# A change to a kernel

A Trainium2 kernel in raw Bass. Each change is traced through the code before it is run; then its result is given, and at the end why.

## The inputs

From the reference program:

~~~python
kernel_name = 'mk_gnn_resnorm_d4_gnn_r8_02c6bc'
~~~

The reference program's inputs, by name, type and shape:

~~~text
x: float32 [6250, 48]
src: int32 [200000]
dst: int32 [200000]
edge_attr_40: float32 [200000, 40]
edge_weight: float32 [200000]
node_type_119: int32 [6250]
node_vec: float32 [6250]
L0_gnn_w_rel1: float32 [48, 48]
L0_gnn_w_root1: float32 [48, 48]
L0_gnn_b1: float32 [48]
L0_gnn_w_rel2: float32 [48, 48]
L0_gnn_w_root2: float32 [48, 48]
L0_gnn_b2: float32 [48]
L3_gnn_W1: float32 [48, 40]
L3_gnn_b1: float32 [48]
L3_gnn_W2: float32 [48, 48]
L3_gnn_b2: float32 [48]
L3_gnn_emb: float32 [119, 32]
L3_gnn_adaptW: float32 [32, 32]
L3_gnn_gamma: float32 [48]
L3_gnn_beta: float32 [48]
~~~

## The kernel

This version passes the check below. Parts that the changes do not touch are left out, as marked.

~~~python
import concourse.bass as bass
from concourse import mybir
from contextlib import ExitStack, contextmanager
F32 = mybir.dt.float32
I32 = mybir.dt.int32
BF16 = mybir.dt.bfloat16
ALU = mybir.AluOpType
ACT = mybir.ActivationFunctionType
AX = mybir.AxisListType.X
ds = bass.ds
N_NODES, D = 6250, 48
N_EDGES = 200000
R, G, NEL = 40, 32, 119
P = 128
TILES = -(-N_NODES // P)
LAST = N_NODES - (TILES - 1) * P
PAD_NODE = TILES * P - 1
D1 = D + 1
BT = 7
BLOCKS = TILES // BT
HALF = BT * P // 2
HALVES = 2 * BLOCKS
CH = 7
CHUNKS = TILES // CH
ROW = TILES * HALF
MAT = HALVES * P * ROW
UNIT = 64
UPH = HALF // UNIT
GRP = 8
EC = 1568
GROUPS = EC // GRP
UNR = 4
QP, QG = 112, 14
QROW = QG * P
E_PAD = EC * P
EXP_BIT = 0x40000000
ADDR_MASK = 0x03FFFFFF
MAT_ROWS = MAT + GRP * P
ACC_ROWS = TILES * P + P
K_L1, A_L1 = 5, 0.8
K_L2, A_L2 = 10, 0.1
PASSES = 2 + K_L1 + K_L2
BG_PASSES = 7
BG_GRP = GROUPS // (BG_PASSES * BLOCKS)
BG_BLOCKS = BG_PASSES * BLOCKS
EPS = 1e-5
CUTOFF = 6.0
PI = 3.141592653589793
SMALL, SHRINK = 2.0 ** 50, 2.0 ** -70
SCAT = 16 * GROUPS
assert BLOCKS * BT == TILES and CHUNKS * CH == TILES and BG_GRP * BG_PASSES * BLOCKS == GROUPS
WORK = BG_GRP * GRP * D1 + 4 * GRP * G + 2 * GRP + GRP * G + 2 * GRP * P
assert UPH * UNIT == HALF and QP * QROW == E_PAD and MAT_ROWS < EXP_BIT >> 4
class Steps:
    def __init__(self, eng, sem):
        self.eng, self.sem, self.base, self.n = eng, sem, 0, 0
    def done(self, ins):
        ins.then_inc(self.sem, 1)
        self.n += 1
        self.eng.wait_ge(self.sem, self.base + self.n)
    @contextmanager
    def loop(self, end, per):
        base, n = self.base, self.n
        with self.eng.Fori(0, end) as i:
            self.base, self.n = base + n + i * per, 0
            yield i
            assert self.n == per, (self.n, per)
        self.base, self.n = base, n + end * per
def gnn_kernel(nc, x, src, dst, edge_attr, edge_weight, node_type, node_vec,
# ... lines 70 to 72 left out
    with ctx:
        def sb(name, shape, dt=F32):
            return ctx.enter_context(nc.sbuf_tensor(name, shape, dt))
        def pb(name):
            return ctx.enter_context(nc.psum_tensor(name, [P, 512], F32))
        def sem(name):
            return ctx.enter_context(nc.semaphore(name))
        def scratch(name, shape, dt=F32):
            if debug and name in debug:
                return debug[name]
            return nc.dram_tensor(name, shape, dt).ap()
        C_d = scratch("C_d", [MAT_ROWS, 1])
        W_d = scratch("W_d", [MAT_ROWS, 1])
# ... lines 86 to 90 left out
        ea_d = scratch("ea_d", [E_PAD, R])
# ... lines 92 to 99 left out
        X = sb("X", [P, TILES, D])
        B = sb("B", [P, TILES, D])
        TMP = sb("TMP", [P, TILES, D])
        ST = sb("ST", [P, 2 * HALF])
# ... lines 104 to 113 left out
        before = sb("before", [P, P], BF16)
# ... lines 115 to 123 left out
        EA = sb("EA", [P, BG_GRP, GRP, R])
# ... lines 125 to 129 left out
        need = sb("need", [1, GROUPS], I32)
# ... lines 131 to 135 left out
        IS = [sb(f"IS{u}", [P, GRP], I32) for u in range(UNR)]
        JS = [sb(f"JS{u}", [P, GRP], I32) for u in range(2)]
        VS = [sb(f"VS{u}", [P, GRP]) for u in range(UNR)]
# ... lines 139 to 146 left out
        at = 0
        def carve(words, dt=F32, of=None, rows=P):
            nonlocal at
            v = (work if of is None else of)[0:rows, at:at + words]
            at += words
            return v if dt == F32 else v.bitcast(dt)
        rng = carve(2 * QG, rows=QP).rearrange("p (k g) -> p k g", k=2)
        rngw = carve(8 * GRP, rows=GROUPS // 2).rearrange("p (k h c) -> p k h c", k=2, h=2)
        ov = carve(4 * GRP * GRP, rows=GROUPS // 2).rearrange("p (k a b) -> p k a b", k=2, a=GRP)
        pairs = carve(2 * GRP * GRP, rows=GROUPS // 2).rearrange("p (a b) -> p a b", a=GRP)
        need2 = carve(2, I32, rows=GROUPS // 2)
        meet = carve(2, rows=GROUPS // 2)
        prior_i = carve(2, I32, rows=GROUPS // 2)
        prior = carve(2, rows=GROUPS // 2)
        lane = carve(1, I32)
        zi = carve(TILES, I32)
        emb_t = carve(G, rows=NEL)
        embT = carve(NEL, rows=G)
        aW = carve(G, rows=G)
        aWT = carve(G, rows=G)
        e2 = carve(G, rows=NEL)
        W1_t = carve(R, rows=D)
        W2_t = carve(D, rows=D)
        assert at <= WORK
        stab = B[:, :, :].rearrange("p t d -> p (t d)")[:, 0:TILES * G].rearrange("p (t g) -> p t g", g=G)
        dtab = Fb[1][:, :, :].rearrange("p t d -> p (t d)")[:, 0:TILES * (G + 1)].rearrange("p (t g) -> p t g", g=G + 1)
        RT = work[0:D1, 0:BT * P]
        at = 0
        CO = carve(BG_GRP * GRP * D1).rearrange("p (q c k) -> p q c k", q=BG_GRP, c=GRP)
        GS = [carve(GRP * G).rearrange("p (c g) -> p c g", c=GRP) for _ in range(2)]
        GD = [carve(GRP * (G + 1)).rearrange("p (c g) -> p c g", c=GRP) for _ in range(2)]
        prod = carve(GRP * G).rearrange("p (c g) -> p c g", c=GRP)
        eaT = carve(GRP * P, rows=R)
        S1 = carve(GRP * P, rows=D1)
        assert at <= WORK, at
        bank = [pb(f"bank{i}") for i in range(4)]
        pair = [ctx.enter_context(nc.psum_tensor(f"pair{i}", [P, 1024], F32)) for i in range(2)]
# ... lines 184 to 188 left out
        def piece(k, as_int=False):
            return (slot_i if as_int else slot_f)[0:QP, k * QROW:(k + 1) * QROW]
        DI, SI, EW, DF, SF, TI, PI_, UF, LO, HB_, AD, KEY = range(12)
# ... lines 192 to 204 left out
        CF = [carve(GRP * D1, of=slots).rearrange("p (c k) -> p c k", c=GRP) for _ in range(2)]
        HG = [carve(GRP * D1, of=slots).rearrange("p (c k) -> p c k", c=GRP) for _ in range(2)]
        MSG = [carve(GRP * D1, of=slots).rearrange("p (c k) -> p c k", c=GRP) for _ in range(2)]
        SC = [carve(GRP * D1, of=slots).rearrange("p (c k) -> p c k", c=GRP) for _ in range(2)]
        SB_ = [carve(GRP * P, of=slots) for _ in range(2)]
        EQ = [carve(GRP * P, of=slots) for _ in range(2)]
        DB = [carve(GRP * P, of=slots) for _ in range(2)]
        PICK = [carve(GRP * P, of=slots) for _ in range(2)]
        HW = [carve(D, of=slots) for _ in range(2)]
        gam = slot_f[:, GRP * TILES * D1:GRP * TILES * D1 + D]
        bet = slot_f[:, GRP * TILES * D1 + D:GRP * TILES * D1 + 2 * D]
        assert at <= CHUNKS * CH * HALF
        accs = [slot_f[:, k * TILES * D1:(k + 1) * TILES * D1].rearrange("p (t k) -> p t k", t=TILES) for k in range(GRP)]
        s_blank = sem("s_blank")
        s_zero = sem("s_zero")
        s_edges = sem("s_edges")
        s_nodes = sem("s_nodes")
        s_w = sem("s_w")
        s_const = sem("s_const")
        s_Czero = sem("s_Czero")
        s_Wzero = sem("s_Wzero")
        s_scr = sem("s_scr")
        s_lists = sem("s_lists")
        s_tr = sem("s_tr")
        s_tr_act = sem("s_tr_act")
        s_tr_dve = sem("s_tr_dve")
        s_keyd = sem("s_keyd")
        s_rng = sem("s_rng")
        s_rngd = sem("s_rngd")
        s_rngb = sem("s_rngb")
        s_need = sem("s_need")
        s_needd = sem("s_needd")
        s_needl = sem("s_needl")
        s_parts = sem("s_parts")
        s_kb = [sem(f"s_kb{u}") for u in range(2)]
        s_cmp = [sem(f"s_cmp{u}") for u in range(2)]
        s_eq = sem("s_eq")
        s_dd = sem("s_dd")
        s_rdy = sem("s_rdy")
        s_sent = sem("s_sent")
        s_arg = sem("s_arg")
        s_sin = sem("s_sin")
        s_idx = sem("s_idx")
        s_sc = [sem(f"s_sc{k}") for k in range(GRP)]
        s_e2 = sem("s_e2")
        s_e2o = sem("s_e2o")
# ... lines 251 to 278 left out
        s_cf = [sem(f"s_cf{u}") for u in range(2)]
        s_hw = [sem(f"s_hw{u}") for u in range(2)]
        s_pick = sem("s_pick")
        s_picked = sem("s_picked")
        s_rows = sem("s_rows")
        s_hg = [sem(f"s_hg{u}") for u in range(2)]
        s_whole = sem("s_whole")
        s_span = sem("s_span")
        s_msg = sem("s_msg")
        s_sm = sem("s_sm")
        s_smo = sem("s_smo")
        s_acc = sem("s_acc")
        s_gb = sem("s_gb")
        s_y = sem("s_y")
        s_pool = sem("s_pool")
        s_dve = sem("s_dve")
        s_out = sem("s_out")
        s_fence = [sem(f"s_fence{n}") for n in range(2)]
        SCRATCH_DMAS = GRP + 2
        ZEROED = 16 * (BLOCKS + 1)
        FIRST_L2 = 2 + K_L1
        def settle(eng, n):
            eng.sem_inc(s_fence[n], 1)
        block = ctx.enter_context(nc.Block())
        PLAN = [(0, 0, "conv1", False, None, 1), (1, 1, "conv2", True, None, 1),
                (2, 0, "l1", False, None, K_L1 // 2), (1 + K_L1, 0, "l1", True, None, 1),
                (FIRST_L2, 1, "l2", False, 0, BG_PASSES // 2),
                (FIRST_L2 + BG_PASSES - 1, 1, "l2", False, BG_PASSES - 1, 1)]
        PLAN += [(p, p % 2, "l2", p == PASSES - 1, None, 1) for p in range(FIRST_L2 + BG_PASSES, PASSES)]
        def beside_block(beside, j):
            return beside * BLOCKS + j
        def beside_groups(beside, j):
            return (beside * BLOCKS + j) * BG_GRP
        def per_block(kind, beside):
            return (kind == "l1") + (0 if beside is None else 4 * BG_GRP)
        @block.sync
        def _(sp):
            for c in range(CHUNKS):
                sp.sem_inc(s_used[c], 1)
            def load_list(t, a):
                sp.dma_start(t[0:QP - 1, :], a[0:(QP - 1) * QROW].rearrange("(q n) -> q n", n=QROW)).then_inc(s_edges, 16)
                sp.dma_start(t[QP - 1:QP, 0:N_EDGES - (QP - 1) * QROW],
                             a[(QP - 1) * QROW:N_EDGES].rearrange("(q n) -> q n", q=1)).then_inc(s_edges, 16)
            def load_nodes(t, a):
                full = (TILES - 1) * P
                if len(a.shape) == 2:
                    sp.dma_start(t[:, 0:TILES - 1, :], a[0:full, :].rearrange("(t p) d -> p t d", p=P)).then_inc(s_nodes, 16)
                    sp.dma_start(t[0:LAST, TILES - 1, :], a[full:N_NODES, :]).then_inc(s_nodes, 16)
                else:
                    sp.dma_start(t[:, 0:TILES - 1], a[0:full].rearrange("(t p) -> p t", p=P),
                                 allow_slow_non_contiguous=True).then_inc(s_nodes, 16)
                    sp.dma_start(t[0:LAST, TILES - 1:TILES], a[full:N_NODES].rearrange("(p o) -> p o", o=1),
                                 allow_slow_non_contiguous=True).then_inc(s_nodes, 16)
            def load_w(t, a):
                sp.dma_start(t, a).then_inc(s_w, 16)
            row = lambda a: a.rearrange("(o n) -> o n", o=1)
            sp.wait_ge(s_blank, 1)
            load_list(piece(DI, True), dst)
# ... lines 337 to 373 left out
            sp.wait_ge(s_needd, 16)
            sp.dma_start(need[0:1, :], need_d.rearrange("(q n) -> q n", q=1)).then_inc(s_needl, 16)
            sp.wait_ge(s_gat, 16 * 2 * TILES)
            sp.wait_ge(s_nodes, 96)
            sp.dma_start(stab_d.rearrange("(t p) g -> p t g", p=P), stab).then_inc(s_tab, 16)
            sp.dma_start(dtab_d.rearrange("(t p) g -> p t g", p=P), dtab).then_inc(s_tab, 16)
# ... lines 380 to 390 left out
            def one_pass(p, parity, kind, last, beside):
                mat = W_d if kind == "l2" else C_d
                halves = mat[0:MAT, :].rearrange("(h p n) o -> h p (n o)", h=HALVES, p=P)
                with sp.Fori(0, BLOCKS) as j:
                    b = p * BLOCKS + j
                    if beside is not None:
                        k = beside * BLOCKS + j
                    def load_ea(q):
                        sp.wait_ge(s_A, k * BG_GRP + q + 1)
                        sp.dma_start(EA[:, q, :, :], ea_d[ds((k * BG_GRP + q) * (GRP * P), GRP * P), :]
                                     .rearrange("(c p) r -> p c r", p=P)).then_inc(s_ea[q], 16)
                    for h in range(2):
# ... lines 403 to 405 left out
                        if beside is not None and h == 1:
                            sp.wait_ge(s_coef, k * BG_GRP + 2)
                            sp.dma_start(coef_d[ds(k, 1), :, :].rearrange("o p n -> (o p) n"),
                                         CO.rearrange("p q c k -> p (q c k)")).then_inc(s_cod, 16)
                        for c in range(CHUNKS):
# ... lines 411 to 413 left out
                            sp.dma_start(slots[:, c * CH * HALF:(c + 1) * CH * HALF],
                                         halves[ds(2 * j + h, 1), :, c * CH * HALF:(c + 1) * CH * HALF].rearrange("o p n -> (o p) n"))\
                                .then_inc(s_load[c], 16)
            sp.wait_ge(s_idx, 1)
            for k in range(GRP):
                sp.wait_ge(s_sc[k], SCAT)
            for p_, par, kind, last, beside, count in PLAN:
                if p_ == FIRST_L2:
                    for k in range(GRP):
                        sp.wait_ge(s_sc[k], 2 * SCAT)
                    sp.wait_ge(s_scr, 16 * SCRATCH_DMAS)
                    sp.wait_ge(s_blank, 2)
                if count == 1:
# ... lines 427 to 439 left out
            with sp.Fori(0, GROUPS // BG_GRP) as i:
                for q in range(BG_GRP):
                    u = q % 2
                    first_node = sp.value_load(base_i[0:1, ds(i * BG_GRP + q, 1)], min_val=0, max_val=(TILES - 1) * P)
                    sp.wait_ge(s_msg, i * BG_GRP + q + 1)
                    sp.dma_start(DB[u], dstf_d[ds((i * BG_GRP + q) * (GRP * P), GRP * P)].partition_broadcast(P)).then_inc(s_cf[u], 16)
                    sp.dma_start(HW[u], h_d[ds(first_node, P), :]).then_inc(s_hw[u], 16)
                    sp.dma_start(CF[u], coef_d[ds(i + 1, 1), :, q * GRP * D1:(q + 1) * GRP * D1]
                                 .rearrange("o p (c k) -> (o p) c k", c=GRP)).then_inc(s_cf[u], 16)
                    sp.dma_start(SB_[u], srcf_d[ds((i * BG_GRP + q) * (GRP * P), GRP * P)].partition_broadcast(P)).then_inc(s_cf[u], 16)
            for k in range(GRP):
                sp.wait_ge(s_sc[k], 3 * SCAT)
            for k in range(GRP):
                sp.dma_start(accs[k], acc_d[k][0:TILES * P, :].rearrange("(t p) k -> p t k", p=P)).then_inc(s_acc, 16)
            sp.dma_start(gam, gamma.partition_broadcast(P)).then_inc(s_gb, 16)
            sp.dma_start(bet, beta.partition_broadcast(P)).then_inc(s_gb, 16)
            sp.wait_ge(s_y, 1)
            full = (TILES - 1) * P
            sp.dma_start(out[0:full, :].rearrange("(t p) d -> p t d", p=P), X[:, 0:TILES - 1, :]).then_inc(s_out, 16)
            sp.dma_start(out[full:N_NODES, :], X[0:LAST, TILES - 1, :]).then_inc(s_out, 16)
            sp.wait_ge(s_out, 32)
            sp.wait_ge(s_Czero, ZEROED)
            sp.wait_ge(s_Wzero, ZEROED)
            sp.wait_ge(s_tab, 32)
            sp.wait_ge(s_hd, 16)
            sp.wait_ge(s_e2d, 16)
        @block.gpsimd
        def _(g):
            st = Steps(g, s_pool)
            st.done(g.memset(ident[:, :], 0.0))
            st.done(g.affine_select(out=ident[:, :], in_=ident[:, :], compare_op=ALU.not_equal, fill=1.0,
                                    base=0, pattern=[[-1, P]], channel_multiplier=1))
            for s in stack:
                st.done(g.memset(s[:, :], 0.0))
                for base in (0, -P // 2):
                    st.done(g.affine_select(out=s[:, :], in_=s[:, :], compare_op=ALU.not_equal, fill=1.0,
                                            base=base, pattern=[[-1, D1]], channel_multiplier=1))
            st.done(g.memset(before[:, :], 1.0))
            st.done(g.affine_select(out=before[:, :], in_=before[:, :], compare_op=ALU.is_gt, fill=0.0,
                                    base=0, pattern=[[1, P]], channel_multiplier=-1))
            st.done(g.memset(ones_bf[:, :], 1.0))
            st.done(g.memset(half_pi[:, :], PI / 2))
            st.done(g.memset(pairs, 1.0))
            pairs4 = pairs.rearrange("p k (j c) -> p k j c", j=2)
            st.done(g.affine_select(out=pairs4, in_=pairs4, compare_op=ALU.not_equal, fill=0.0, base=0,
                                    pattern=[[1, GRP], [0, 2], [-1, GRP]], channel_multiplier=0))
            st.done(g.iota(spare[:, :], pattern=[[P, GRP]], base=MAT, channel_multiplier=1))
            st.done(g.iota(lane, pattern=[[0, 1]], base=TILES * P, channel_multiplier=1))
            st.done(g.iota(prior_i, pattern=[[1, 2]], base=-1, channel_multiplier=2))
            st.done(g.tensor_copy(prior, prior_i))
            g.tensor_copy(lanef[:, :], lane).then_inc(s_const, 1)
            def gather(to, table, index):
                return g.indirect_dma_start(out=to, out_offset=None, in_=table, in_offset=bass.IndirectOffsetOnAxis(ap=index, axis=0))
            g.wait_ge(s_nodes, 96)
            g.wait_ge(s_e2d, 16)
            for t in range(TILES):
                gather(stab[:, t, :], emb[:, :], zi[:, t:t + 1]).then_inc(s_gat, 16)
                gather(dtab[:, t, 0:G], e2_d[:, :], zi[:, t:t + 1]).then_inc(s_gat, 16)
            slot_free, sent, landed_reg = (g.alloc_register(n) for n in ("slot_free", "sent", "landed"))
            def scatter(mat, zeroed, first, prepare, static_wait):
                g.wait_ge(zeroed, ZEROED)
                def send(k, q):
                    g.indirect_dma_start(out=mat[:, :], out_offset=bass.IndirectOffsetOnAxis(ap=IS[q][:, k:k + 1], axis=0),
                                         in_=VS[q][:, k:k + 1], in_offset=None, compute_op=ALU.add).then_inc(s_sc[k], 16)
                for r in range(UNR):
                    prepare(r, r)
                    for k in range(GRP):
                        send(k, r)
                        g.wait_ge(s_sc[k], first + 16 * (r + 1))
                    g.sem_inc(s_sent, 1)
                with st.loop(GROUPS // UNR - 1, UNR * prepare.steps) as i:
                    for q in range(UNR):
                        r = UNR * i + (UNR + q)
                        landed = g.value_load(need[0:1, ds(r, 1)], min_val=16, max_val=SCAT)
                        prepare(r, q)
                        g.reg_mov(slot_free, 16 * r + first)
                        g.reg_mov(sent, landed + (first + 16))
                        g.reg_mov(landed_reg, landed + first)
                        g.wait_ge(*static_wait)
                        for k in range(1, GRP):
                            g.wait_ge(s_sc[k], landed_reg)
                        for k in range(GRP):
                            if k:
                                g.wait_ge(*static_wait)
                            g.wait_ge(s_sc[k], slot_free)
                            if k:
                                g.wait_ge(s_sc[k - 1], sent)
                            send(k, q)
                        g.sem_inc(s_sent, 1)
                for k in range(GRP):
                    g.wait_ge(s_sc[k], first + SCAT)
            def counted(r, q):
                g.wait_ge(s_rdy, r + 3)
            counted.steps = 0
            def weighed(r, q):
                by_slot = lambda t: t.rearrange("p (k n) -> p k n", k=GRP)[:, :, ds(r, 1)].squeeze(2)
                st.done(g.tensor_copy(IS[q][:, :], by_slot(idx)))
                st.done(g.tensor_copy(VS[q][:, :], by_slot(wsum[:, :])))
            weighed.steps = 2
            g.wait_ge(s_needl, 16)
            scatter(C_d, s_Czero, 0, counted, (s_needl, 16))
            g.wait_ge(s_idx, 1)
            scatter(W_d, s_Wzero, SCAT, weighed, (s_needl, 16))
            def cols(t, n):
                return t[:, ds(n * GRP, GRP)]
            g.wait_ge(s_tab, 32)
            g.wait_ge(s_blank, 2)
            rows_free = g.alloc_register("rows_free")
            def gather_rows(n, u, use):
                if not (isinstance(use, int) and use == 0):
                    g.reg_mov(slot_free, 256 * use)
                    g.reg_mov(rows_free, n + 1)
                    g.wait_ge(s_ga[u], slot_free)
                    g.wait_ge(s_coef, rows_free)
                    settle(g, 0)
# ... lines 555 to 567 left out
            def scatter_msg(n, u):
                st.done(g.tensor_copy(IS[u][:, :], cols(sidx, n)))
                g.reg_mov(slot_free, 16 * n + 2 * SCAT)
                g.reg_mov(rows_free, n + 3)
                for k in range(GRP):
                    g.wait_ge(s_idx, 1)
                    g.wait_ge(s_sc[k], slot_free)
                    if k == 0:
                        g.wait_ge(s_smo, rows_free)
                    g.indirect_dma_start(out=acc_d[k][:, :], out_offset=bass.IndirectOffsetOnAxis(ap=IS[u][:, k:k + 1], axis=0),
                                         in_=SC[u][:, k, :], in_offset=None, compute_op=ALU.add).then_inc(s_sc[k], 16)
            def gather_h(n, u):
                g.reg_mov(slot_free, n + 1)
                g.wait_ge(s_rows, slot_free)
                settle(g, 0)
                st.done(g.tensor_copy(JS[u][:, :], cols(dstT, n)))
                settle(g, 0)
                for c in range(GRP):
                    gather(HG[u][:, c, 0:D], h_d[:, :], JS[u][:, c:c + 1]).then_inc(s_hg[u], 16)
            g.wait_ge(s_hd, 16)
            g.wait_ge(s_free, 1)
            wide = g.value_load(wide_i[0:1, 0:1], min_val=0, max_val=1)
            steps = st.base, st.n
            with g.If(wide > 0):
                with st.loop(GROUPS // 2, 4) as i:
                    for u in range(2):
                        gather_h(2 * i + u, u)
                        g.reg_mov(slot_free, 128 * i + 128)
                        g.wait_ge(s_hg[u], slot_free)
                        g.sem_inc(s_whole, 1)
                        scatter_msg(2 * i + u, u)
            with g.Else():
                st.base, st.n = steps
                g.sem_inc(s_whole, GROUPS)
                with st.loop(GROUPS // 2, 2) as i:
                    for u in range(2):
                        scatter_msg(2 * i + u, u)
            for k in range(GRP):
                g.wait_ge(s_sc[k], 3 * SCAT)
        @block.scalar
        def _(act):
            act.sem_inc(s_evA, 2)
            act.sem_inc(s_Ao, 1)
            act.sem_inc(s_smo, 2)
            act.wait_ge(s_zero, 1)
            zero = TMP[:, :, :].rearrange("p t d -> p (t d)")
            def clear(mat, s):
                zw = 2 * HALF
                zn = MAT // P // zw // BLOCKS
                act.dma_start(mat[MAT:MAT_ROWS, :].rearrange("(p k) o -> p (k o)", k=GRP), zero[:, 0:GRP]).then_inc(s, 16)
                rows = mat[0:MAT, :].rearrange("(p a n) o -> p a (n o)", p=P, n=zw)
                for n in range(BLOCKS):
                    act.dma_start(rows[:, n * zn:(n + 1) * zn, :], zero[:, 0:zw].unsqueeze(1).to_broadcast([P, zn, zw])).then_inc(s, 16)
            clear(C_d, s_Czero)
            for gq in range(QG):
                act.wait_ge(s_tr, gq + 1)
                for k, t in enumerate((keyT, srcT)):
                    ins = act.copy(t[:, :].rearrange("p (q g) -> p q g", g=QG)[:, :, gq], bank[gq % 2][:, k * QP:(k + 1) * QP])
                ins.then_inc(s_tr_act, 1)
            for n, (to, frm) in enumerate(((embT, bank[4][0:G, 0:NEL]), (aWT, bank[5][0:G, 0:G]),
                                           (W1T[:, :], bank[6][0:R, 0:D]), (W2b[0:D, :], bank[7][0:D, 0:D]),
                                           (e2, bank[4][0:NEL, 0:G]))):
                act.wait_ge(s_e2, n + 1)
                act.copy(to, frm).then_inc(s_e2o, 1)
            clear(W_d, s_Wzero)
            for k in range(GRP):
                act.dma_start(acc_d[k].rearrange("(p a n) d -> p a (n d)", p=P, a=2),
                              zero[:, 0:ACC_ROWS * D1 // P // 2].unsqueeze(1).to_broadcast([P, 2, ACC_ROWS * D1 // P // 2])).then_inc(s_scr, 16)
            n_pad = (E_PAD - N_EDGES) * R // P
            act.dma_start(ea_d[N_EDGES:E_PAD, :].rearrange("e r -> (e r)").rearrange("(p n) -> p n", p=P), zero[:, 0:n_pad]).then_inc(s_scr, 16)
            act.dma_start(ea_d[0:N_EDGES, :].rearrange("(p e) r -> p (e r)", p=64), edge_attr.rearrange("(p e) r -> p (e r)", p=64)).then_inc(s_scr, 16)
            act.wait_ge(s_arg, 1)
            act.activation(ewT[:, :], ewT[:, :], ACT.Sin, bias=half_pi[:, :], scale=-PI / CUTOFF).then_inc(s_sin, 1)
            def root():
                for blk in range(BLOCKS):
                    root.n += 1
                    act.wait_ge(s_rt, root.n)
                    if root.n > 1:
                        act.wait_ge(s_rm, root.n - 1)
                    act.copy(RT[0:D, :], pair[0][0:D, 0:BT * P]).then_inc(s_rta, 1)
            root.n = 0
            def sqrt(a):
                sqrt.n += 1
                act.wait_ge(s_var, sqrt.n)
                act.activation(a[:, :], a[:, :], ACT.Sqrt).then_inc(s_sd, 1)
            sqrt.n = 0
            def one_pass(p, parity, kind, last, beside):
                with act.Fori(0, BLOCKS) as j:
                    b = p * BLOCKS + j
                    def hidden(q, what):
                        n = beside_groups(beside, j) + q
                        if what == "ea":
                            act.wait_ge(s_A, n + (1 + BG_GRP))
                            act.copy(eaT, pair[0][0:R, :]).then_inc(s_Ao, 1)
                        else:
                            act.wait_ge(s_B, n + 1)
                            act.activation(S1[0:D, :], pair[1][0:D, :], ACT.Silu, bias=eb1_t[:, :]).then_inc(s_Bo, 1)
# ... lines 665 to 686 left out
            with act.Fori(0, GROUPS // 2) as i:
                for u in range(2):
# ... lines 689 to 693 left out
                    for k in range(GRP):
                        act.wait_ge(s_sc[k], 16 * n + (2 * SCAT - 16))
                    act.copy(SC[u].rearrange("p c k -> p (c k)"), bank[u][:, 0:GRP * D1]).then_inc(s_smo, 1)
            sqrt(var)
            sqrt(var)
        @block.tensor
        def _(pe):
            pe.sem_inc(s_dd, 2)
            pe.sem_inc(s_join, 1)
            pe.sem_inc(s_A, BG_GRP)
            pe.sem_inc(s_sm, 2)
            pe.wait_ge(s_const, 1)
            pe.wait_ge(s_lists, 1)
            for gq in range(QG):
# ... lines 708 to 713 left out
                last.then_inc(s_tr, 1)
            pe.wait_ge(s_w, 16 * 14)
            nc.tensor.transpose(bank[4][0:G, 0:NEL], emb_t, ident[0:NEL, 0:NEL]).then_inc(s_e2, 1)
            nc.tensor.transpose(bank[5][0:G, 0:G], aW, ident[0:G, 0:G]).then_inc(s_e2, 1)
# ... lines 718 to 723 left out
            with pe.Fori(0, GROUPS // 2) as i:
                for u in range(2):
                    r = 2 * i + u
                    pe.wait_ge(s_eq, r + 1)
                    pe.wait_ge(s_rdy, r + 1)
                    settle(pe, 1)
                    for k in range(GRP):
# ... lines 731 to 736 left out
            def root(k):
                for blk in range(BLOCKS):
                    root.n += 1
                    pe.wait_ge(s_f, BLOCKS * k + blk + 1)
                    if root.n > 1:
                        pe.wait_ge(s_rta, root.n - 1)
                    for t in range(BT):
                        last = nc.tensor.transpose(pair[0][0:D, t * P:(t + 1) * P], Fb[k][:, blk * BT + t, 0:D], ident[:, :])
                    last.then_inc(s_rt, 1)
                    pe.wait_ge(s_rta, root.n)
                    pe.wait_ge(s_rb, root.n)
                    for t in range(BT):
                        last = nc.tensor.matmul(bank[6][:, t * D:(t + 1) * D], RT[:, t * P:(t + 1) * P], w_root[:, k, :], start=True, stop=True)
                    last.then_inc(s_rm, 1)
            root.n = 0
            def one_pass(p, parity, kind, last, beside):
                join_with = stack[{"conv1": 0, "conv2": 1}.get(kind, 2)]
                with pe.Fori(0, BLOCKS) as j:
# ... lines 755 to 776 left out
                    for h in range(2):
                        pe.wait_ge(s_evA, 2 * b + (h + 1))
                        pe.wait_ge(s_evD, 2 * b + (h + 1))
                        for c in range(CHUNKS):
# ... lines 781 to 783 left out
                            pe.wait_ge(s_load[c], 32 * b + 16 * (h + 1))
                            pe.wait_ge(s_f, p * BLOCKS + (c + 1))
                            settle(pe, 1)
                            for t in range(c * CH, (c + 1) * CH):
# ... lines 788 to 797 left out
                    ins.then_inc(s_join, 1)
            pe.wait_ge(s_rdy, GROUPS + 2)
            root(0)
            for p_, par, kind, last, beside, count in PLAN:
# ... lines 802 to 824 left out
        def _(v):
# ... lines 826 to 843 left out
            v.memset(piece(SI, True), PAD_NODE).then_inc(s_blank, 1)
            v.wait_ge(s_edges, 96)
            I = lambda k: piece(k, True)
            v.tensor_copy(piece(SF), I(SI))
# ... lines 848 to 889 left out
            def by_chunk(t, n):
                return t[:, ds(n * GRP, GRP)].unsqueeze(2).to_broadcast([P, GRP, P])
# ... lines 892 to 894 left out
            def compare(r, u, use):
                v.wait_ge(s_kb[u], 32 * use + 32)
                v.wait_ge(s_dd, r + 1)
                wide = lambda t: by_slot(t[:, :], r).to_broadcast([P, GRP, P])
                v.tensor_tensor(cube(eqk[u]), cube(keyB[u]), wide(keyT), ALU.is_equal)
                v.tensor_tensor(cube(eqs), cube(srcB[u]), wide(srcT), ALU.is_equal).then_inc(s_cmp[u], 1)
                v.wait_ge(s_cmp[u], use + 2)
                v.tensor_tensor(cube(eqk_before[u]), cube(eqk[u]), before_all, ALU.mult)
                v.tensor_tensor(cube(eqs_before[u]), cube(eqs), before_all, ALU.mult).then_inc(s_eq, 1)
                v.wait_ge(s_eq, r + 1)
            def conclude(r, u, q):
                v.wait_ge(s_dd, r + 3)
                v.wait_ge(s_sent, r + 1)
                sums = bank[4 + u][:, 0:GRP * 6].rearrange("p (k s) -> p k s", s=6)
                at = lambda t: by_slot(t, r).squeeze(2)
# ... lines 910 to 917 left out
                v.tensor_reduce(at(wsum[:, :]), sums[:, :, 0:3], AX, ALU.add)
                v.tensor_copy(VS[q][:, :], sums[:, :, 3]).then_inc(s_rdy, 1)
                v.wait_ge(s_rdy, r + 3)
            compare(0, 0, 0)
            with st.loop(GROUPS // UNR - 1, 2 * UNR) as i:
# ... lines 923 to 945 left out
            bc = lambda t: t[:, :].unsqueeze(2).to_broadcast([P, TILES, D])
            v.wait_ge(s_nodes, 96)
            v.wait_ge(s_tab, 32)
            v.memset(Fb[1][:, :, :], 1.0)
# ... lines 950 to 952 left out
            def root(k):
                for blk in range(BLOCKS):
                    root.n += 1
                    v.wait_ge(s_rm, root.n)
                    o = B[:, blk * BT:(blk + 1) * BT, :]
                    rows = bank[6][:, 0:BT * D].rearrange("p (t d) -> p t d", d=D)
                    if k == 0:
                        v.tensor_copy(o, rows).then_inc(s_rb, 1)
                    else:
                        v.tensor_tensor(o, rows, X[:, blk * BT:(blk + 1) * BT, :], ALU.add).then_inc(s_rb, 1)
                v.wait_ge(s_rb, root.n + 1)
            root.n = 0
            def sqrt_done():
                sqrt_done.n += 1
                v.wait_ge(s_sd, sqrt_done.n)
# ... lines 968 to 986 left out
            def one_pass(p, parity, kind, last, beside):
                fc, fn = Fb[parity], Fb[1 - parity]
                with st.loop(BLOCKS, per_block(kind, beside) + (kind == "l1" and last)) as j:
                    b = p * BLOCKS + j
                    def coefficients(q):
                        n = beside_groups(beside, j) + q
                        u = q % 2
                        v.wait_ge(s_ga[u], 256 * (beside_block(beside, j) * (BG_GRP // 2) + q // 2) + 256)
                        v.tensor_tensor(cwm[:, :], ewT[:, ds(n * GRP, GRP)], GD[u][:, :, G], ALU.mult)
                        st.done(v.tensor_tensor(prod, GS[u], GD[u][:, :, 0:G], ALU.mult))
                        st.done(v.tensor_reduce(adapt[:, :], prod, AX, ALU.add))
# ... lines 998 to 1000 left out
                        ga = bank[3][:, 0:GRP * D].rearrange("p (c d) -> p c d", d=D)
                        st.done(v.tensor_tensor(CO[:, q, :, 0:D], ga, adapt[:, :].unsqueeze(2).to_broadcast([P, GRP, D]), ALU.add))
                        st.done(v.tensor_copy(CO[:, q, :, D], GD[u][:, :, G]))
                        v.tensor_tensor(CO[:, q, :, 0:D], CO[:, q, :, 0:D], cwm[:, :].unsqueeze(2).to_broadcast([P, GRP, D]), ALU.mult).then_inc(s_coef, 1)
                        v.wait_ge(s_coef, n + 3)
                    for h in range(2):
# ... lines 1007 to 1013 left out
                    jv = joined[:, 0:BT * D1].rearrange("p (t k) -> p t k", k=D1)
                    tiles = ds(j * BT, BT)
                    if kind == "conv1":
                        v.tensor_copy(deg[:, tiles], jv[:, :, D])
# ... lines 1018 to 1021 left out
                        v.tensor_tensor(TMP[:, tiles, :], jv[:, :, 0:D], B[:, tiles, :], ALU.add).then_inc(s_joinrd, 1)
                    elif kind == "l1":
                        v.tensor_tensor(fn[:, tiles, 0:D], jv[:, :, 0:D], fc[:, tiles, 0:D], ALU.add).then_inc(s_joinrd, 1)
                        v.wait_ge(s_joinrd, b + 2)
                        st.done(v.tensor_tensor(fn[:, tiles, 0:D], fn[:, tiles, 0:D], acoef[:, tiles].unsqueeze(2).to_broadcast([P, BT, D]), ALU.mult))
                        ins = v.tensor_tensor(fn[:, tiles, 0:D], fn[:, tiles, 0:D], B[:, tiles, :], ALU.add)
                        if last:
                            st.done(ins)
                        else:
                            ins.then_inc(s_f, 1)
                    else:
                        v.scalar_tensor_tensor(fn[:, tiles, 0:D], jv[:, :, 0:D], 1.0 - A_L2, B[:, tiles, :], ALU.mult, ALU.add).then_inc(s_joinrd, 1)
                        if not last:
                            v.wait_ge(s_joinrd, b + 2)
                            v.sem_inc(s_f, 1)
            root(0)
            for p_, par, kind, last, beside, count in PLAN:
                if kind == "conv2":
                    v.wait_ge(s_Czero, ZEROED)
                    v.wait_ge(s_Wzero, ZEROED)
                    v.wait_ge(s_scr, 16 * SCRATCH_DMAS)
                if p_ == FIRST_L2:
                    v.wait_ge(s_rm, 2 * BLOCKS)
                    v.memset(S1, 1.0)
                    v.memset(CO, 0.0).then_inc(s_blank, 1)
                if count == 1:
                    one_pass(p_, par, kind, last, beside)
                else:
                    with st.loop(count, 2 * BLOCKS * per_block(kind, beside)) as i:
                        one_pass(p_ + 2 * i, par, kind, False, None if beside is None else beside + 2 * i)
                        one_pass(p_ + 1 + 2 * i, 1 - par, kind, False, None if beside is None else beside + 1 + 2 * i)
                fn = Fb[1 - par]
                if p_ == 0:
                    root(1)
                if not last:
                    continue
                v.wait_ge(s_joinrd, (p_ + 1) * BLOCKS + 1)
                if kind == "conv2":
                    layernorm(X[:, :, :])
# ... lines 1061 to 1073 left out
                else:
                    st.done(v.tensor_tensor(TMP[:, :, :], feats(fn), X[:, :, :], ALU.add))
                    layernorm(X[:, :, :])
                    v.sem_inc(s_h, 1)
                    continue
                v.sem_inc(s_f, BLOCKS)
            for u in range(2):
                ins = v.memset(HG[u][:, :, D], 1.0)
            ins.then_inc(s_free, 1)
            with v.Fori(0, GROUPS // 2) as i:
                for u in range(2):
                    n = 2 * i + u
                    v.wait_ge(s_cf[u], 48 * i + 48)
                    v.tensor_tensor(cube(PICK[u]), cube(DB[u]), window[:, ds(n, 1)].unsqueeze(2).to_broadcast([P, GRP, P]), ALU.is_equal).then_inc(s_pick, 1)
                    v.wait_ge(s_sm, n + 1)
                    v.tensor_tensor(cube(EQ[u]), cube(SB_[u]), by_chunk(srcT, n), ALU.is_equal)
# ... lines 1090 to 1103 left out
            v.wait_ge(s_gb, 32)
            wide = lambda t: t.unsqueeze(1).to_broadcast([P, TILES, D])
            st.done(v.tensor_tensor(TMP[:, :, :], TMP[:, :, :], wide(gam), ALU.mult))
            st.done(v.tensor_tensor(TMP[:, :, :], TMP[:, :, :], wide(bet), ALU.add))
            st.done(v.tensor_tensor(TMP[:, :, :], TMP[:, :, :], X[:, :, :], ALU.add))
            layernorm(X[:, :, :])
            v.sem_inc(s_y, 1)
_INS = ['x', 'src', 'dst', 'edge_attr_40', 'edge_weight', 'node_type_119', 'node_vec',
        'L0_gnn_w_rel1', 'L0_gnn_w_root1', 'L0_gnn_b1', 'L0_gnn_w_rel2', 'L0_gnn_w_root2', 'L0_gnn_b2',
        'L3_gnn_W1', 'L3_gnn_b1', 'L3_gnn_W2', 'L3_gnn_b2', 'L3_gnn_emb', 'L3_gnn_adaptW', 'L3_gnn_gamma', 'L3_gnn_beta']
_OUTS = [((N_NODES, D), 'float32')]
def kernel(**inputs):
# ... lines 1116 to 1121 left out
    for name in _INS:
        a = _np.ascontiguousarray(inputs[name])
        arrays[f"in_{name}"] = a
        args.append(nc.dram_tensor(f"in_{name}", a.shape, _mybir.dt.from_np(a.dtype), kind="ExternalInput").ap())
    for i, (shape, dtype) in enumerate(_OUTS):
        dt = _mybir.dt.from_np(_np.dtype(dtype))
        args.append(nc.dram_tensor(f"out_{i}", shape, dt, kind="ExternalOutput").ap())
# ... lines 1129 to 1132 left out
~~~

## The check

Each version is built for the chip and then run in the instruction-level simulator with its race detector on. The run must end, and the outputs must be finite and agree with the reference within bounds. A version can fail by a data race, a semaphore race, a deadlock, NaN or inf, wrong values, a read of memory that it has not written, or a refusal by the build. The simulator fills memory that was never written with NaN and refuses most reads of bytes that still belong to an earlier tile.

## Change 1, to the kernel above

~~~diff
--- before.py
+++ after.py
@@ -221,8 +221,8 @@
         s_nodes = sem("s_nodes")
         s_w = sem("s_w")
         s_const = sem("s_const")
-        s_Czero = sem("s_Czero")
-        s_Wzero = sem("s_Wzero")
+        s_Czero = [sem(f"s_Czero{u}") for u in range(2)]
+        s_Wzero = [sem(f"s_Wzero{u}") for u in range(2)]
         s_scr = sem("s_scr")
         s_lists = sem("s_lists")
         s_tr = sem("s_tr")
@@ -294,8 +294,10 @@
         s_dve = sem("s_dve")
         s_out = sem("s_out")
         s_fence = [sem(f"s_fence{n}") for n in range(2)]
-        SCRATCH_DMAS = GRP + 2
-        ZEROED = 16 * (BLOCKS + 1)
+        ZERO_PIECES, EA_PIECES = 49, 25
+        PACED = ZERO_PIECES + GRP + EA_PIECES
+        SCRATCH_DMAS = GRP + 1 + EA_PIECES
+        ZEROED = (16 * (-(-ZERO_PIECES // 2) + 1), 16 * (ZERO_PIECES // 2))
         FIRST_L2 = 2 + K_L1
         def settle(eng, n):
             eng.sem_inc(s_fence[n], 1)
@@ -458,8 +460,10 @@
             sp.dma_start(out[0:full, :].rearrange("(t p) d -> p t d", p=P), X[:, 0:TILES - 1, :]).then_inc(s_out, 16)
             sp.dma_start(out[full:N_NODES, :], X[0:LAST, TILES - 1, :]).then_inc(s_out, 16)
             sp.wait_ge(s_out, 32)
-            sp.wait_ge(s_Czero, ZEROED)
-            sp.wait_ge(s_Wzero, ZEROED)
+            for u in range(2):
+                sp.wait_ge(s_Czero[u], ZEROED[u])
+            for u in range(2):
+                sp.wait_ge(s_Wzero[u], ZEROED[u])
             sp.wait_ge(s_tab, 32)
             sp.wait_ge(s_hd, 16)
             sp.wait_ge(s_e2d, 16)
@@ -497,35 +501,39 @@
                 gather(dtab[:, t, 0:G], e2_d[:, :], zi[:, t:t + 1]).then_inc(s_gat, 16)
             slot_free, sent, landed_reg = (g.alloc_register(n) for n in ("slot_free", "sent", "landed"))
             def scatter(mat, zeroed, first, prepare, static_wait):
-                g.wait_ge(zeroed, ZEROED)
+                for u in range(2):
+                    g.wait_ge(zeroed[u], ZEROED[u])
                 def send(k, q):
                     g.indirect_dma_start(out=mat[:, :], out_offset=bass.IndirectOffsetOnAxis(ap=IS[q][:, k:k + 1], axis=0),
                                          in_=VS[q][:, k:k + 1], in_offset=None, compute_op=ALU.add).then_inc(s_sc[k], 16)
-                for r in range(UNR):
+                def one_round(r, q):
+                    landed = g.value_load(need[0:1, ds(r, 1)], min_val=16, max_val=SCAT)
+                    prepare(r, q)
+                    g.reg_mov(slot_free, 16 * r + first)
+                    g.reg_mov(sent, landed + (first + 16))
+                    g.reg_mov(landed_reg, landed + first)
+                    g.wait_ge(*static_wait)
+                    for k in range(1, GRP):
+                        g.wait_ge(s_sc[k], landed_reg)
+                    for k in range(GRP):
+                        if k:
+                            g.wait_ge(*static_wait)
+                        g.wait_ge(s_sc[k], slot_free)
+                        if k:
+                            g.wait_ge(s_sc[k - 1], sent)
+                        send(k, q)
+                    g.sem_inc(s_sent, 1)
+                for r in range(2):
                     prepare(r, r)
                     for k in range(GRP):
                         send(k, r)
                         g.wait_ge(s_sc[k], first + 16 * (r + 1))
                     g.sem_inc(s_sent, 1)
+                for r in range(2, UNR):
+                    one_round(r, r)
                 with st.loop(GROUPS // UNR - 1, UNR * prepare.steps) as i:
                     for q in range(UNR):
-                        r = UNR * i + (UNR + q)
-                        landed = g.value_load(need[0:1, ds(r, 1)], min_val=16, max_val=SCAT)
-                        prepare(r, q)
-                        g.reg_mov(slot_free, 16 * r + first)
-                        g.reg_mov(sent, landed + (first + 16))
-                        g.reg_mov(landed_reg, landed + first)
-                        g.wait_ge(*static_wait)
-                        for k in range(1, GRP):
-                            g.wait_ge(s_sc[k], landed_reg)
-                        for k in range(GRP):
-                            if k:
-                                g.wait_ge(*static_wait)
-                            g.wait_ge(s_sc[k], slot_free)
-                            if k:
-                                g.wait_ge(s_sc[k - 1], sent)
-                            send(k, q)
-                        g.sem_inc(s_sent, 1)
+                        one_round(UNR * i + (UNR + q), q)
                 for k in range(GRP):
                     g.wait_ge(s_sc[k], first + SCAT)
             def counted(r, q):
@@ -611,14 +619,20 @@
             act.sem_inc(s_smo, 2)
             act.wait_ge(s_zero, 1)
             zero = TMP[:, :, :].rearrange("p t d -> p (t d)")
-            def clear(mat, s):
+            def clear(mat, s, first, end):
+                if first == 0:
+                    act.dma_start(mat[MAT:MAT_ROWS, :].rearrange("(p k) o -> p (k o)", k=GRP), zero[:, 0:GRP]).then_inc(s[0], 16)
                 zw = 2 * HALF
-                zn = MAT // P // zw // BLOCKS
-                act.dma_start(mat[MAT:MAT_ROWS, :].rearrange("(p k) o -> p (k o)", k=GRP), zero[:, 0:GRP]).then_inc(s, 16)
+                zn = MAT // P // zw // ZERO_PIECES
                 rows = mat[0:MAT, :].rearrange("(p a n) o -> p a (n o)", p=P, n=zw)
-                for n in range(BLOCKS):
-                    act.dma_start(rows[:, n * zn:(n + 1) * zn, :], zero[:, 0:zw].unsqueeze(1).to_broadcast([P, zn, zw])).then_inc(s, 16)
-            clear(C_d, s_Czero)
+                for n in range(first, end):
+                    if n >= 2:
+                        act.wait_ge(s[n % 2], 16 * (n // 2 + (n + 1) % 2))
+                    act.dma_start(rows[:, n * zn:(n + 1) * zn, :], zero[:, 0:zw].unsqueeze(1).to_broadcast([P, zn, zw])).then_inc(s[n % 2], 16)
+            act.wait_ge(s_edges, 96)
+            act.wait_ge(s_nodes, 96)
+            act.wait_ge(s_w, 16 * 14)
+            clear(C_d, s_Czero, 0, 4)
             for gq in range(QG):
                 act.wait_ge(s_tr, gq + 1)
                 for k, t in enumerate((keyT, srcT)):
@@ -629,13 +643,24 @@
                                            (e2, bank[4][0:NEL, 0:G]))):
                 act.wait_ge(s_e2, n + 1)
                 act.copy(to, frm).then_inc(s_e2o, 1)
-            clear(W_d, s_Wzero)
+            clear(C_d, s_Czero, 4, ZERO_PIECES)
+            def pace():
+                pace.n += 1
+                act.wait_ge(s_rdy, pace.n * GROUPS // PACED + 2)
+            pace.n = 0
+            for n in range(ZERO_PIECES):
+                pace()
+                clear(W_d, s_Wzero, n, n + 1)
             for k in range(GRP):
+                pace()
                 act.dma_start(acc_d[k].rearrange("(p a n) d -> p a (n d)", p=P, a=2),
                               zero[:, 0:ACC_ROWS * D1 // P // 2].unsqueeze(1).to_broadcast([P, 2, ACC_ROWS * D1 // P // 2])).then_inc(s_scr, 16)
             n_pad = (E_PAD - N_EDGES) * R // P
             act.dma_start(ea_d[N_EDGES:E_PAD, :].rearrange("e r -> (e r)").rearrange("(p n) -> p n", p=P), zero[:, 0:n_pad]).then_inc(s_scr, 16)
-            act.dma_start(ea_d[0:N_EDGES, :].rearrange("(p e) r -> p (e r)", p=64), edge_attr.rearrange("(p e) r -> p (e r)", p=64)).then_inc(s_scr, 16)
+            by_part = lambda a: a.rearrange("(p k e) r -> p k (e r)", p=64, k=EA_PIECES)
+            for k in range(EA_PIECES):
+                pace()
+                act.dma_start(by_part(ea_d[0:N_EDGES, :])[:, k, :], by_part(edge_attr)[:, k, :]).then_inc(s_scr, 16)
             act.wait_ge(s_arg, 1)
             act.activation(ewT[:, :], ewT[:, :], ACT.Sin, bias=half_pi[:, :], scale=-PI / CUTOFF).then_inc(s_sin, 1)
             def root():
@@ -1037,8 +1062,10 @@
             root(0)
             for p_, par, kind, last, beside, count in PLAN:
                 if kind == "conv2":
-                    v.wait_ge(s_Czero, ZEROED)
-                    v.wait_ge(s_Wzero, ZEROED)
+                    for u in range(2):
+                        v.wait_ge(s_Czero[u], ZEROED[u])
+                    for u in range(2):
+                        v.wait_ge(s_Wzero[u], ZEROED[u])
                     v.wait_ge(s_scr, 16 * SCRATCH_DMAS)
                 if p_ == FIRST_L2:
                     v.wait_ge(s_rm, 2 * BLOCKS)
~~~

### Trace

1. Hunks in order.
- Semaphores: `s_Czero` and `s_Wzero` become lists of two.
- Constants: `ZERO_PIECES` 49, `EA_PIECES` 25, `PACED`, a new `SCRATCH_DMAS`, and `ZEROED` as a pair.
- Sync tail: waits on both elements of each list.
- GpSimd `scatter`: the zero wait is doubled, the loop body becomes `one_round`, and rounds 2 and 3 move from the fully serial form to `one_round`.
- ScalarE `clear`: takes a range and waits for an older piece. Three waits precede it; C is split 0..4 and 4..49; W, `acc_d` and `ea_d` copies are preceded by `pace()` on `s_rdy`; the `ea_d` copy is split in 25.
- VectorE before conv2: doubled zero waits.

2. Sizes. TILES = 49, BLOCKS = 7, HALF = 448, HALVES = 14, ROW = 49*448 = 21952, MAT = 14*128*21952 = 39337984. MAT // P = 307328; divided by zw = 896 that is 343; divided by 49 gives zn = 7. Pieces cover `rows` indices 0..343 exactly, so no strip of either matrix stays unwritten. The zero source is `[P, 7, 896]`, a broadcast of `zero[:, 0:896]`, and TMP has 49*48 = 2352 words per partition.

3. Zero counts. Even n runs 0, 2, ..., 48: 25 pieces, plus the pad DMA on `s[0]`, so 26*16 = 416. Odd n gives 24 pieces, 384. `ZEROED` is (16*(25+1), 16*24) = (416, 384), which matches. For W the pad is sent only under `first == 0`, that is once, from `clear(W_d, s_Wzero, 0, 1)`. For C it comes from the call 0..4.

4. Can the piece wait be met by the wrong completions? The wait is `16 * (n // 2 + (n + 1) % 2)` on `s[n % 2]`.
- n = 2: 32, which is pad plus piece 0, all that was issued on `s[0]`.
- n = 3: 16, piece 1 alone.
- n = 24: 16*13, pad plus twelve even pieces.
- n = 48: 16*25, pad plus 24 even pieces.
- n = 47: 16*23, the 23 odd pieces 1..45.
Each wait asks for everything issued so far on its semaphore. The Trainium skill's DMA page warns that a partial count over two DMAs in flight proves nothing; here no count is partial.

5. `s_scr`. Eight `acc_d` clears, one pad of `ea_d`, 25 copies: 34. `SCRATCH_DMAS` = 8 + 1 + 25 = 34. Its readers, sync at FIRST_L2 and VectorE at conv2, wait for 544, the full total.

6. The `ea_d` split. 200000 = 64*25*125. `by_part(...)[:, k, :]` is `[64, 5000]` float32, 20000 contiguous bytes per row, with the same pattern on both sides. The 25 pieces tile each 3125-edge stripe. The pad rows 200000..200704 stay a separate DMA. DRAM to DRAM from the ScalarE queue needs no cast or accumulate, so it is legal there.

7. Does pacing ask for more than `s_rdy` reaches? `pace.n` runs 1..82 and 49 + 8 + 25 = 82 calls are made. The first threshold is 196 // 82 + 2 = 4; call 41 gives 98 + 2 = 100; call 82 gives 198. VectorE's `conclude` ends with `v.wait_ge(s_rdy, r + 3)`, which for r = 195 is 198, and TensorE waits `GROUPS + 2` = 198. The last threshold is reached precisely when the last group is concluded.

8. Does concluding groups depend on ScalarE work now placed behind the pace? `conclude(r)` waits `s_dd` (TensorE) and `s_sent` (GpSimd). GpSimd's C scatter waits `s_Czero`, whose clears are all issued before the first `pace()`. On GpSimd `s_Wzero` is waited only in the second scatter, after the C scatter and after `s_idx`. The TensorE comparison loop needs keyT and srcT, which ScalarE copies before the paced part, and the e2 copies also come earlier. The remaining candidate is `s_sin`: the Sin activation now sits after threshold 198. Where VectorE waits `s_sin` is in left-out lines. Printed use of the Sin result is `cwm` in `coefficients`, long after grouping. No printed line places that wait before the loop.

9. New early waits on ScalarE: `s_edges` 96, `s_nodes` 96, `s_w` 224. VectorE waits `s_edges` 96, GpSimd waits `s_nodes` 96 and TensorE waits `s_w` 224, so these totals are reached. Do the sync queue's loads stand behind something ScalarE produces after this point? The first load follows only `s_blank` 1, set by VectorE. The remaining load calls are among unseen lines 337 to 373. No printed link shows the waits around them coming from ScalarE.

10. `one_round(2, 2)` and `(3, 3)`. The Python integers reach `ds(2, 1)`, `reg_mov(slot_free, 32 + first)` and `prepare`. The static prepare calls already passed integers to `by_slot`. The loaded value has `min_val=16`. What computes the values of `need` is left out, but `prior_i` is iota base -1, multiplier 2, step 1, so its entry for r is r - 1. That suggests 16*(r-1) at least: 16 for r = 2, 32 for r = 3, inside the bound. Rounds 0 and 1 would give values under 16, and those stay static.

11. Ordering in these rounds. After round 1 every `s_sc[k]` is at first + 32, by its own wait. Round 2: slot_free 32 + first is met; sent is first + 32 or first + 48. If need is 32, column k waits until column k-1's round 2 landed. Round 3: slot_free 48 + first means each column's round 2 landed before its next send, so increments of one `s_sc[k]` never overlap. The first loop trip, r = 4, needs 64 + first, consistent with four rounds.

12. Is a VS slot overwritten while round 2 or 3 still reads it? Round 2 is no longer waited out before `s_sent`. Round 3 cannot finish issue until all round 2 columns landed. `conclude(6)` reuses slot 2 and stands to round 2 as `conclude(8)` stands to round 4 in the existing loop, with `s_sent` counted identically. For the W scatter, `prepare` for r = 6 follows issue of round 5, hence rounds up to 4 have landed. The step counts of `weighed` outside the loop are kept by `Steps.n`, and `st.loop` sees only four calls per trip.

13. TMP as the zero source is read later than before. VectorE, ahead of conv2, waits both C elements, both W elements and `s_scr`, so all zero readers are covered there. Readers of `W_d` follow the scatter, which waits both elements. Two extra semaphores leave the printed list below the 256 on the core, of which some are reserved.

14. Weighing. All counts match exactly, each in-flight wait is full, and the paced chain ends at a value the grouping reaches by itself. The riskiest new access is the pipelined scatter of rounds 2 and 3, closed by `g.wait_ge(s_sc[k], slot_free)` together with `landed_reg`. The residual risks are the hidden place of the `s_sin` wait, where an early one would hang, and the hidden order of sync loads. The forecast is a pass.

Verdict before the run: it passes the check (chance of passing: 80 in 100).

### Result

The version passed the check.

## Why change 1 passed

A near version failed with a semaphore race:

~~~text
SemaphoreRace: Activation (I-3825) waits for semaphore $106 s_Czero >= 32, which can be met by Activation (I-3821) (incremented it to 16), Activation (I-3822) (incremented it to 32) and also by Activation (I-3822) (incremented it to 32), Activation (I-3823) (incremented it to 48): on hardware the wait may pass after either.
~~~

From that version to this one (the hunks that bear on the fault; 3 others are left out):

~~~diff
--- before.py
+++ after.py
@@ -222,6 +222,6 @@
         s_w = sem("s_w")
         s_const = sem("s_const")
-        s_Czero = sem("s_Czero")
-        s_Wzero = sem("s_Wzero")
+        s_Czero = [sem(f"s_Czero{u}") for u in range(2)]
+        s_Wzero = [sem(f"s_Wzero{u}") for u in range(2)]
         s_scr = sem("s_scr")
         s_lists = sem("s_lists")
@@ -298,5 +298,5 @@
         PACED = ZERO_PIECES + GRP + EA_PIECES
         SCRATCH_DMAS = GRP + 1 + EA_PIECES
-        ZEROED = 16 * (ZERO_PIECES + 1)
+        ZEROED = (16 * (-(-ZERO_PIECES // 2) + 1), 16 * (ZERO_PIECES // 2))
         FIRST_L2 = 2 + K_L1
         def settle(eng, n):
@@ -619,5 +622,5 @@
             def clear(mat, s, first, end):
                 if first == 0:
-                    act.dma_start(mat[MAT:MAT_ROWS, :].rearrange("(p k) o -> p (k o)", k=GRP), zero[:, 0:GRP]).then_inc(s, 16)
+                    act.dma_start(mat[MAT:MAT_ROWS, :].rearrange("(p k) o -> p (k o)", k=GRP), zero[:, 0:GRP]).then_inc(s[0], 16)
                 zw = 2 * HALF
                 zn = MAT // P // zw // ZERO_PIECES
@@ -625,6 +628,6 @@
                 for n in range(first, end):
                     if n >= 2:
-                        act.wait_ge(s, 16 * n)
-                    act.dma_start(rows[:, n * zn:(n + 1) * zn, :], zero[:, 0:zw].unsqueeze(1).to_broadcast([P, zn, zw])).then_inc(s, 16)
+                        act.wait_ge(s[n % 2], 16 * (n // 2 + (n + 1) % 2))
+                    act.dma_start(rows[:, n * zn:(n + 1) * zn, :], zero[:, 0:zw].unsqueeze(1).to_broadcast([P, zn, zw])).then_inc(s[n % 2], 16)
             act.wait_ge(s_edges, 96)
             act.wait_ge(s_nodes, 96)
~~~

The easiest place to break was the pacing wait inside `clear`, which keeps few zero pieces in flight. In the near version it was `act.wait_ge(s, 16 * n)` on one semaphore. At n = 2 it asks for 32, but the pad, piece 0 and piece 1 are all in flight on that semaphore, 48 in total. The message fits: I-3821, I-3822 and I-3823, by issue order the pad, piece 0 and piece 1, bring `s_Czero` to 16, 32 and 48, and the wait for 32 can be met by different ones of them.

The passing version sends pieces to `s[n % 2]` and waits `16 * (n // 2 + (n + 1) % 2)`. For n = 2 that is 32 on `s[0]`, the pad plus piece 0; for n = 3 it is 16 on `s[1]`, piece 1. At n = 48 it is 400, the pad and 24 even pieces. Each wait asks for everything issued so far on its semaphore. `ZEROED` is then (416, 384), 26 and 24 transfers.

The deciding rule is the message's: a wait must not be open to different increments. The Trainium skill's DMA page gives the ground: two transfers in flight on one semaphore can fill a partial count together. What the near version does on a chip was not run; its final wait of 16 * 50 still covered all 50 transfers.

The trace in hindsight. Step 4 decided it, with the right cause: it tested whether other completions could meet the piece wait, and its values at n = 2, 3, 24, 47 and 48 recount correctly. Step 14's "each in-flight wait is full" is too broad: it holds for the zero pieces, but by step 11 the `sent` wait of round 2 can be first + 32 when column k-1's round 2 is already sent, and it is safe because round 1 had been waited out.

Steps 8 and 9 rested on left-out lines for the place of the `s_sin` wait and the order of the sync loads; the pass settles in the simulator that neither hangs. Step 10 guessed `need` from `prior_i`, and the run met no bound error. Step 12 compared with the loop without the starting count of `s_sent`, which is not printed. Step 13 took the writers of TMP before conv2 as seen, though part of `one_pass` is left out.

To carry over. When a queue of DMAs is paced by waiting for an older one, check at each wait that the value equals everything issued so far on that semaphore, counting any extra transfer such as the pad, or that each transfer it leaves out was issued only after the counted ones had completed. If neither holds, a later transfer's completion can help to meet it.
